# Layer norm feeding LoRA attention and a top-two expert mixture, summed

A Trainium2 kernel in raw Bass, and a series of changes to it. Each change is traced through the code, then its result is given.

The kernel runs eight batches of 512 tokens through hand-placed instruction streams on five engines, ordered only by semaphores. `projections` normalises each batch, forms q, k and v, routes each token to two of eight experts and scatters its row into `xg_scr`. `slot_tiles` then runs 72 tiles of 128 rows through gate, up and down products, with the low halves of the gate and up weights held in slots 2 and 3 of `stack`. `batches` runs attention over four groups of heads, each with its own slot of `stack`: rows 0 to 63 hold q and k parts, rows 64 to 95 are zero, and rows 96 and 97 hold the negated maxima against ones. gpsimd gathers the expert rows and adds them to the residual.

## The inputs

The reference program's inputs, by name, type and shape:

~~~text
L0_attn_x: float32 [8, 512, 256]
L0_attn_Wq: float32 [256, 256]
L0_attn_bq: float32 [256]
L0_attn_Wk: float32 [256, 256]
L0_attn_bk: float32 [256]
L0_attn_Wv: float32 [256, 256]
L0_attn_bv: float32 [256]
L0_attn_Wo: float32 [256, 256]
L0_attn_bo: float32 [256]
L0_attn_Aq: float32 [8, 256]
L0_attn_Bq: float32 [256, 8]
L0_attn_Av: float32 [8, 256]
L0_attn_Bv: float32 [256, 8]
L0_ffn_router_w: float32 [256, 8]
L0_ffn_router_b: float32 [8]
L0_ffn_we_gate: float32 [8, 256, 256]
L0_ffn_we_up: float32 [8, 256, 256]
L0_ffn_we_down: float32 [8, 256, 256]
~~~

## The kernel

This version passes the check below. Parts that the changes do not touch are left out, as marked.

~~~python
from contextlib import ExitStack
import concourse.bass as bass
from concourse import mybir
P = 128
ALU = mybir.AluOpType
ACT = mybir.ActivationFunctionType
X = mybir.AxisListType.X
F32 = mybir.dt.float32
F32R = mybir.dt.float32r
I32 = mybir.dt.int32
U32 = mybir.dt.uint32
B, T, C = 8, 512, 256
H, D, R = 16, 16, 8
E = 8
NTOK = B * T
TT = T // P
CC = C // P
G = 4
HG = H // G
UNITS = B * G
NS = HG * TT
STEPS = 2 * TT
EPS = 1e-5
LORA_SCALE = 4.0
ZROW = 96
KROWS = 98
REG_TILES = NTOK // P + 1
REG = REG_TILES * P
SLOT_TILES = 2 * NTOK // P + E
SPARE_TILES = E
ROWS = E * REG + SPARE_TILES * P
C_ID, C_TRI, C_ONE = 0, P, 2 * P
C_IOTA = 3 * P
C_BASE = C_IOTA + TT * E
C_THR = C_BASE + TT * E
C_LOW = C_THR + E * 32
C_P = C_LOW + E * E
C_PAD = C_P + 1
C_END = C_PAD + E
PLAN = {
# ... lines 41 to 45 left out
EPI = ["OT", "NT0", "NT1", "WO0", "WO1", "WO2", "WO3"]
LAST_BATCH = {"NT0", "NT1", "WO0", "WO1", "WO2", "WO3"}
KINDS = {"first": 0, "mid": 1, "last": B - 1}
def uses(kind, g, i):
    out = []
    for name in PLAN.get((g, i), []):
        if kind == "first" and (name in LAST_BATCH or (name == "OT" and g == 0)):
            continue
        if kind == "last" and name == "MT" and g == G - 1:
            continue
        out.append(name)
    return out
def listed(kind):
    return [(g, n) for g in range(G) for i in range(STEPS) for n in uses(kind, g, i)]
N_FIRST, N_MID, N_LAST = len(listed("first")), len(listed("mid")), len(listed("last"))
# ... lines 61 to 71 left out
def lora_attention_moe(nc, x, wqT, wkT, wvT, woT, bq, bk, bv, bo, aq, bqT, av, bvT, rw, rb, wg, wu, wd, cst, out):
    qk_scr = nc.dram_tensor("qk_scr", [2, H, 2, D, NTOK], F32).ap()
    v_scr = nc.dram_tensor("v_scr", [NTOK, C], F32).ap()
    xg_scr = nc.dram_tensor("xg_scr", [ROWS, C], F32).ap()
    yg_scr = nc.dram_tensor("yg_scr", [SLOT_TILES * P, C], F32).ap()
    tab_scr = nc.dram_tensor("tab_scr", [P, 2], I32).ap()
    ctx = ExitStack()
    with ctx:
        def sb(name, shape, dt=F32):
            return ctx.enter_context(nc.sbuf_tensor(name, shape, dt))
        def sem(name):
            return ctx.enter_context(nc.semaphore(name))
        def sems(*names):
            return [sem(n) for n in names]
        consts = sb("consts", [P, C_END])
# ... lines 87 to 145 left out
        pad_i = sb("pad_i", [P, E], I32)
        zero_rows = sb("zero_rows", [P, C])
        stack = sb("stack", [P, G, 2, HG * T], F32R)
        v_st = sb("v_st", [P, TT, C])
        v_aug = sb("v_aug", [P, G, TT, HG, 32])
        with nc.sbuf_tensor("wd_lo", [P, E, CC, C], F32R) as wd_lo:
            pass
        probs = sb("probs", [P, 2, HG * T])
        wgu_lo = stack[:, 2:4, :, :].rearrange("p g a n -> p (g a n)").rearrange("p (e k n) -> p e k n", e=E, k=CC)
        staged = v_aug[:, :, :, :, :].rearrange("p g t h d -> p (g t h d)")
        staged_gu = staged[:, 0:CC * 2 * C].rearrange("p (k n) -> p k n", k=CC)
# ... lines 157 to 168 left out
        def tiles_at(start, n, width):
            return work[:, start:start + n * width].rearrange("p (s c) -> p s c", s=n)
        xg = tiles_at(0, 4, C)
        th, hg, hid = tiles_at(4 * C, 2, C), tiles_at(6 * C, 2, C), tiles_at(8 * C, 2, C)
        yt = tiles_at(10 * C, 2, C)
        xgT = qk_hi[:, :, :].rearrange("p s (l n) -> p s l n", l=2)
        hidT = qk_lo[:, :, :].rearrange("p s (l n) -> p s l n", l=2)
        ident, tri, ones = (consts[:, c:c + P] for c in (C_ID, C_TRI, C_ONE))
        iota_e = consts[:, C_IOTA:C_IOTA + TT * E].rearrange("p (t e) -> p t e", t=TT)
        base_e = consts[:, C_BASE:C_BASE + TT * E].rearrange("p (t e) -> p t e", t=TT)
        s_ps = ctx.enter_context(nc.psum_tensor("s_ps", [P, 4, T], F32))
        st_ps = ctx.enter_context(nc.psum_tensor("st_ps", [P, 2, T], F32))
        o_ps = ctx.enter_context(nc.psum_tensor("o_ps", [P, T], F32))
        misc = ctx.enter_context(nc.psum_tensor("misc", [P, T], F32))
        p_ps, a_xt_ps, v_ps = s_ps[:, 0:2, :], s_ps[:, 2:4, :], st_ps
        rt_ps, rk_ps = o_ps, misc
        prep_ps = [misc, o_ps, p_ps[:, 0, :], p_ps[:, 1, :]]
        gu_ps, dn_ps, xt_ps, ht_ps = s_ps[:, 0:2, :], s_ps[:, 2:4, :], st_ps, [o_ps, misc]
        w_in, staged_in, whi_done, wlo_done = sems("w_in", "staged_in", "whi_done", "wlo_done")
        settled, bvw, setup = sems("settled", "bvw", "setup")
        prep_full, prep_done = sems("prep_full", "prep_done")
        x_ld = sems("x_ld0", "x_ld1")
        ln_chain, guessed, newton_chain, rstd_done, ln_done = sems("ln_chain", "guessed", "newton_chain", "rstd_done", "ln_done")
        axt_full, xnT_done, qk_full, hi_done, lo_done = sems("axt_full", "xnT_done", "qk_full", "hi_done", "lo_done")
        qk_out = sems("qk_out0", "qk_out1")
        v_full, v_copied, v_out = sems("v_full", "v_copied", "v_out")
        rt_full, logits_done, route_chain, route_ready = sems("rt_full", "logits_done", "route_chain", "route_ready")
        rk_full, row_done, rank_chain, egap_done, pos_ready = sems("rk_full", "row_done", "rank_chain", "egap_done", "pos_ready")
        scattered, ct_full = sems("scattered", "ct_full")
        tab_chain, tab_ready, tab_out, tab_in, rows_ready = sems("tab_chain", "tab_ready", "tab_out", "tab_in", "rows_ready")
        halves_set, zeroed, pad_out, spare_out = sems("halves_set", "zeroed", "pad_out", "spare_out")
        xg_in = [sem(f"xg_in{s}") for s in range(4)]
        y_out = sems("y_out0", "y_out1")
        rows_in, ones_in, xlo_done, hlo_done = sems("rows_in", "ones_in", "xlo_done", "hlo_done")
        xt_full, xgT_done, gu_full, th_done, hg_chain, h_done = sems("xt_full", "xgT_done", "gu_full", "th_done", "hg_chain", "h_done")
        ht_full, hT_done, dn_full, y_done = sems("ht_full", "hT_done", "dn_full", "y_done")
        misc_full, misc_free = sems("misc_full", "misc_free")
        stack_in = [sem(f"stack_in{g}") for g in range(G)]
        max_in = [sem(f"max_in{g}") for g in range(G)]
        s_full, max_done, st_full, exp_done = sems("s_full", "max_done", "st_full", "exp_done")
        av_done, vst_in, vaug_done, osb_ready = sems("av_done", "vst_in", "vaug_done", "osb_ready")
        mt_chain, ot_chain = sems("mt_chain", "ot_chain")
        posg_done, wg_done, yb_in, comb_chain, comb_done = sems("posg_done", "wg_done", "yb_in", "comb_chain", "comb_done")
        res_in, res_out = sems("res_in", "res_out")
        N_W = 15
        LO_SLOTS = (2, 3)
        STACK_DMAS = 5
        SETUPS = 2 * (G - len(LO_SLOTS))
        NEWTON = 3
        LN_LINKS, NEWTON_LINKS = TT + 4, 4 * NEWTON
        ROUTE_LINKS, RANK_LINKS = 10, 5
        COMB_LINKS = 3
        TABLE_LINKS = 13
        block = ctx.enter_context(nc.Block())
        def chain(eng, signal, start):
            n = [0]
            def link(ins):
                n[0] += 1
                ins.then_inc(signal, 1)
                eng.wait_ge(signal, start + n[0])
            return link, n
        def settle(eng):
            eng.sem_inc(settled, 1)
        def wait_if(eng, signal, value):
            if not isinstance(value, int) or value > 0:
                eng.wait_ge(signal, value)
        def projections(eng, body):
            body(0, 0, 3)
            with eng.Fori(0, (B - 4) // 2) as i:
                body(2 * i + 1, 1, 3)
                body(2 * i + 2, 0, 3)
            for a in range(B - 3, B):
                body(a, a % 2, min(3, B - 1 - a))
        def slot_tiles(eng, step):
            for s in (-2, -1, 0, 1):
                step(s, s // 2, s)
            turns = (SLOT_TILES - 4) // 8
            with eng.Fori(0, turns) as i:
# ... lines 247 to 250 left out
        def batches(eng, body):
            body(0, "first")
            with eng.Fori(1, B - 1) as b:
                body(b, "mid")
            body(B - 1, "last")
        def rows_of(dram, a):
            return dram[bass.ds(a * T, T), :].rearrange("(t p) c -> p t c", p=P)
        @block.sync
        def _(sp):
            def load_x(a, s):
                sp.dma_start(x_in[:, s, :, :], rows_of(x, a)).then_inc(x_ld[s], 16)
            def store_qk(a, m):
                sp.wait_ge(lo_done, 4 * a + (m + 1))
                settle(sp)
                for part, src in ((0, qk_hi), (1, qk_lo)):
                    sp.dma_start(qk_scr[m % 2, 8 * (m // 2):8 * (m // 2) + 8, part, :, bass.ds(a * T, T)],
                                 src[:, m % 2, :].bitcast(F32)).then_inc(qk_out[m % 2], 16)
            def load_stack(a, g):
                cols, hs = bass.ds(a * T, T), slice(HG * g, HG * g + HG)
                q_pair = qk_scr[0, hs, :, :, cols].rearrange("h l d n -> (l d) h n")
                k_pair = qk_scr[1, hs, :, :, cols].rearrange("h l d n -> (l d) h n")
                k_hi, k_lo = (qk_scr[1, hs, p, :, cols].rearrange("h d n -> d h n") for p in (0, 1))
                for row, j, src in ((0, 0, q_pair), (32, 0, q_pair), (0, 1, k_pair), (32, 1, k_lo), (48, 1, k_hi)):
                    dst = stack[row:row + src.shape[0], g, j, :].bitcast(F32).rearrange("p (h n) -> p h n", h=HG)
                    sp.dma_start(dst, src).then_inc(stack_in[g], 16)
            def load_max(b, g, freed):
                sp.wait_ge(misc_free, freed)
                for row, src in ((ZROW, nmax_hi), (ZROW + 1, nmax_lo)):
                    sp.dma_start(stack[row:row + 1, g, 0, :].bitcast(F32).rearrange("p (r q) -> p r q", r=NS),
                                 src[:, :].bitcast(F32)).then_inc(max_in[g], 16)
            load_x(0, 0)
            sp.dma_start(consts[:, :], cst).then_inc(w_in, 16)
            for dst, src in ((wq_s, wqT), (wk_s, wkT), (wv_s, wvT), (wo_s, woT), (rw_s, rw)):
                sp.dma_start(dst[:, :, :], src.rearrange("(k p) n -> p k n", p=P)).then_inc(w_in, 16)
            for dst, src in ((aq_s, aq), (bqT_s, bqT), (av_s, av), (bvT_s, bvT), (bv_s, bv), (bo_row, bo), (rb_row, rb)):
                sp.dma_start(dst[:, :], src).then_inc(w_in, 16)
            sp.dma_start(bias_qk[:, 0, :], bq).then_inc(w_in, 16)
            sp.dma_start(bias_qk[:, 1, :], bk).then_inc(w_in, 16)
            load_x(1, 1)
            sp.wait_ge(ln_done, TT)
            load_x(2, 0)
            sp.wait_ge(zeroed, 1)
            for k in range(SPARE_TILES):
                sp.dma_start(xg_scr[E * REG + k * P:E * REG + (k + 1) * P, :], zero_rows[:, :]).then_inc(spare_out, 16)
            def expert_weights(e):
                wait_if(sp, wlo_done, e)
                settle(sp)
                for src, dst in ((wg, staged_gu[:, :, 0:C]), (wu, staged_gu[:, :, C:2 * C]), (wd, staged_d)):
                    sp.dma_start(dst, src[bass.ds(e, 1), :, :].rearrange("e (k p) n -> p (e k) n", p=P)).then_inc(staged_in, 16)
            def load_table():
                sp.wait_ge(tab_ready, 1)
                sp.dma_start(tab_scr, tab_i[:, :]).then_inc(tab_out, 16)
                sp.wait_ge(tab_out, 16)
                sp.dma_start(tab_row[:, :], tab_scr.rearrange("(o p) c -> o (p c)", o=1)).then_inc(tab_in, 16)
            def project(a, s, more):
                expert_weights(a)
                sp.wait_ge(v_copied, 2 * a + 2)
                settle(sp)
                sp.dma_start(rows_of(v_scr, a), v_out_st[:, :, :]).then_inc(v_out, 16)
                for m in range(4):
                    store_qk(a, m)
                    if m == 1 and more == 3:
                        sp.wait_ge(ln_done, TT * a + 2 * TT)
                        settle(sp)
                        load_x(a + 3, 1 - s)
                    if m == 1 and more == 0:
                        sp.wait_ge(setup, SETUPS)
                        for q in range(2):
                            sp.wait_ge(qk_out[q], 64 * (B - 1))
                        load_stack(0, 0)
                        load_table()
            projections(sp, project)
            sp.wait_ge(v_out, 16 * B)
            for s in range(2):
                sp.wait_ge(qk_out[s], 64 * B)
            sp.wait_ge(tab_in, 16)
            sp.wait_ge(spare_out, 16 * SPARE_TILES)
            sp.wait_ge(scattered, 16 * 2 * TT * B)
            sp.wait_ge(pad_out, 16 * E)
            xg_t = xg_scr.rearrange("(n p) c -> n p c", p=P)
            def load_xg(s, c):
                n = sp.value_load(tab_row[0:1, bass.ds(2 * s, 1)], min_val=0, max_val=ROWS // P - 1)
                wait_if(sp, xt_full, s - 3)
                sp.dma_start(xg[:, c % 4, :], xg_t[bass.ds(n, 1), :, :].rearrange("o p c -> (o p) c")).then_inc(xg_in[c % 4], 16)
            def expert_step(s, half, c):
                if c == -2:
                    for k in range(2):
                        load_xg(k, k)
                if c + 4 < SLOT_TILES:
                    load_xg(s + 4, c + 4)
                if c == -2:
                    load_max(0, 0, 1)
                    load_stack(0, 1)
                if c >= 1:
                    sp.wait_ge(y_done, s)
                    sp.dma_start(yg_scr[bass.ds(P * s - P, P), :], yt[:, (c - 1) % 2, :]).then_inc(y_out[(c - 1) % 2], 16)
            slot_tiles(sp, expert_step)
            def load_v(b):
                wait_if(sp, vaug_done, G * b)
                if not isinstance(b, int):
                    settle(sp)
                sp.dma_start(v_st[:, :, :], rows_of(v_scr, b)).then_inc(vst_in, 16)
            def load_res(d):
                wait_if(sp, res_out, 16 * d)
                if not isinstance(d, int):
                    settle(sp)
                sp.dma_start(res, rows_of(x, d)).then_inc(res_in, 16)
            def store_out(d, freed):
                sp.wait_ge(misc_free, freed)
                if not isinstance(d, int):
                    settle(sp)
                sp.dma_start(rows_of(out, d), res).then_inc(res_out, 16)
            sp.wait_ge(gu_full, SLOT_TILES)
            for g in LO_SLOTS:
                for rows, j in ((slice(64, ZROW), slice(0, 2)), (slice(ZROW, KROWS), slice(1, 2))):
                    sp.dma_start(stack[rows, g, j, :].bitcast(F32), stack[rows, 0, j, :].bitcast(F32)).then_inc(rows_in, 16)
                load_stack(0, g)
            load_v(0)
            sp.wait_ge(dn_full, SLOT_TILES)
            for s in range(2):
                sp.wait_ge(y_out[s], 16 * (SLOT_TILES // 2))
            def attention(b, kind):
                if kind != "first":
                    sp.wait_ge(st_full, NS * G * b)
                    settle(sp)
                    load_stack(b, 3)
                else:
                    load_res(0)
                def max_of_next(g):
                    load_max(b if g < 3 else b + 1, (g + 1) % G, misc_before(b, kind, g, "MT") + 1)
                def next_stack(g):
                    sp.wait_ge(st_full, NS * G * b + NS * (g + 1))
                    settle(sp)
                    load_stack(b + 1, g)
                max_of_next(0)
                if kind != "last":
                    load_v(b + 1)
                    next_stack(0)
                max_of_next(1)
                if kind != "last":
                    next_stack(1)
                if kind != "first":
                    store_out(b - 1, misc_before(b, kind, 1, "WO3") + 1)
                max_of_next(2)
                if kind != "last":
                    next_stack(2)
                    if kind != "first":
                        load_res(b)
                    max_of_next(3)
                elif kind != "first":
                    load_res(b)
# ... lines 402 to 405 left out
        def _(pe):
# ... lines 407 to 416 left out
            def transpose_x(a, s):
                pe.wait_ge(ln_done, TT * a + TT)
                for k in range(CC):
                    wait_if(pe, xnT_done, 2 * a - 1 + k)
                    for t in range(TT):
                        last = pe.transpose(a_xt_ps[:, k, P * t:P * t + P], xn[:, s, t, P * k:P * k + P], ident)
                    last.then_inc(axt_full, 1)
            def ranks(a):
                pe.wait_ge(route_ready, a + 1)
                wait_if(pe, row_done, a)
                pe.matmul(rk_ps[:, 0:TT * E], tri, both[:, :, :].rearrange("p t e -> p (t e)"), start=True, stop=False)
                pe.matmul(rk_ps[:, 0:TT * E], ones, before[:, :, :].rearrange("p t e -> p (t e)"), start=False, stop=True)\
                    .then_inc(rk_full, 1)
# ... lines 430 to 481 left out
            def score(v, g, k):
                j, t = k // TT, k % TT
                wait_if(pe, max_done, NS * v + (k - 3))
                pe.matmul(s_ps[:, k % 4, :], stack[0:ZROW, g, 0, T * j + P * t:T * j + P * t + P],
                          stack[0:ZROW, g, 1, T * j:T * j + T], start=True, stop=True).then_inc(s_full, 1)
            pe.wait_ge(row_done, B)
            pe.wait_ge(lo_done, 4 * B)
# ... lines 489 to 500 left out
            def expert_of(c):
                return pe.snap(expert_reg[c % 4], min_val=0, max_val=E - 1)
            def transpose_tile(s, half, c):
                pe.wait_ge(xg_in[c % 4], tile_loads(s, c))
                wait_if(pe, xlo_done, s - 1)
                for k in range(CC):
                    last = pe.transpose(xt_ps[:, c % 2, P * k:P * k + P], xg[:, c % 4, P * k:P * k + P], ident)
                last.then_inc(xt_full, 1)
            def tile_loads(s, c):
                return 16 * (s // 4 + 1) if isinstance(s, int) else 4 * s + (16 - 4 * (c % 4))
            def load_expert(s, c):
                pe.reg_load(expert_reg[c % 4], tab_row[0:1, bass.ds(2 * s + 1, 1)])
# ... lines 513 to 520 left out
            def gate_up(s, c):
                e = expert_of(c)
                pe.wait_ge(xgT_done, s + 1)
                pe.wait_ge(xlo_done, s + 1)
                wait_if(pe, h_done, s - 1)
                next_expert = (lambda: load_expert(s + 1, c + 1)) if c + 1 < SLOT_TILES else None
                product(gu_ps[:, c % 2, :], xgT[:, c % 2, :, :], wgu_hi, wgu_lo, e, next_expert).then_inc(gu_full, 1)
            def transpose_hidden(s, c):
                pe.wait_ge(h_done, s + 1)
                wait_if(pe, hlo_done, s - 1)
                for k in range(CC):
                    last = pe.transpose(ht_ps[c % 2][:, P * k:P * k + P], hid[:, c % 2, P * k:P * k + P], ident)
                last.then_inc(ht_full, 1)
            def down(s, c):
                e = expert_of(c)
                pe.wait_ge(hT_done, s + 1)
                pe.wait_ge(hlo_done, s + 1)
                wait_if(pe, y_done, s - 1)
                product(dn_ps[:, c % 2, 0:C], hidT[:, c % 2, :, :], wd_hi, wd_lo, e).then_inc(dn_full, 1)
            def expert_step(s, half, c):
                if c + 2 < SLOT_TILES:
                    transpose_tile(s + 2, half, c + 2)
                if 0 <= c + 1 < SLOT_TILES:
                    gate_up(s + 1, c + 1)
                if 0 <= c < SLOT_TILES:
                    transpose_hidden(s, c)
                if c >= 1:
                    down(s - 1, c - 1)
            load_expert(0, 0)
            slot_tiles(pe, expert_step)
            def score_t(u, g, n):
                t, j = n // HG, n % HG
                wait_if(pe, exp_done, NS * u + (n - 1))
                pe.matmul(st_ps[:, n % 2, :], stack[0:KROWS, g, 1, T * j + P * t:T * j + P * t + P],
                          stack[0:KROWS, g, 0, T * j:T * j + T], start=True, stop=True).then_inc(st_full, 1)
            def attend(w, g, t, half):
                if t == 0 and half == 0:
                    pe.wait_ge(vaug_done, w + 1)
                    wait_if(pe, osb_ready, w)
                pe.wait_ge(exp_done, NS * w + HG * (t + 1))
                n = T // 2 * half
                for j in range(HG):
                    last = pe.matmul(o_ps[32 * j:32 * j + 32, n:n + T // 2], v_aug[:, g, t, j, :],
                                     probs[:, t % 2, T * j + n:T * j + n + T // 2],
                                     start=(t == 0 and half == 0), stop=(t == TT - 1 and half == 1), tile_position=(0, 32 * j))
                if half == 1:
                    last.then_inc(av_done, 1)
            pe.wait_ge(y_done, SLOT_TILES)
            pe.wait_ge(hlo_done, SLOT_TILES)
            pe.wait_ge(h_done, SLOT_TILES)
            pe.wait_ge(stack_in[1], 16 * STACK_DMAS)
            for k in range(NS):
                score(1, 1, k)
            pe.wait_ge(rows_in, 16 * 2 * len(LO_SLOTS))
            def attention(b, kind):
                for g in range(G):
                    u = G * b + g
                    ahead = kind != "last" or g < 2
                    for i in range(STEPS):
                        if i == 0:
                            pe.wait_ge(max_in[g], 32 * b + 32)
                            if ahead:
                                a = b if g < 2 else b + 1
                                pe.wait_ge(stack_in[(g + 2) % G], 16 * STACK_DMAS * a + 16 * STACK_DMAS)
                        for q in range(2):
                            score_t(u, g, 2 * i + q)
                            if ahead:
                                score(u + 2, (g + 2) % G, 2 * i + q)
                            if q == 0 and i >= 2:
                                attend(u, g, i // 2 - 1, i % 2)
                            elif q == 0 and (kind != "first" or g > 0):
                                attend(u - 1, (g - 1) % G, TT - 1, i)
                        for name in uses(kind, g, i):
                            use(b, kind, g, name)
            batches(pe, attention)
            for half in range(2):
                attend(UNITS - 1, G - 1, TT - 1, half)
            for name in EPI:
                use(0, "epi", 0, name)
        @block.scalar
        def _(act):
            def copy_xnT(a, s):
                wait_if(act, rt_full, a - 1)
                for k in range(CC):
                    act.wait_ge(axt_full, 2 * a + (k + 1))
                    act.copy(xnT[:, s, k, :], a_xt_ps[:, k, :]).then_inc(xnT_done, 1)
            def weight_exp(a):
                act.wait_ge(route_ready, a + 1)
                act.activation(egap[:, :], gap[:, :], ACT.Exp).then_inc(egap_done, 1)
            def zero_pads():
                act.wait_ge(zeroed, 1)
                act.wait_ge(tab_ready, 1)
                rows = [act.value_load(pad_i[0:1, e:e + 1], min_val=e * REG, max_val=e * REG + NTOK) for e in range(E)]
                for row in rows:
                    act.dma_start(xg_scr[bass.ds(row, P), :], zero_rows[:, :]).then_inc(pad_out, 16)
            def project(a, s, more):
                wait_if(act, v_out, 16 * a)
# ... lines 618 to 655 left out
            def use(b, kind, g, name):
                if name in ("NT0", "NT1"):
                    act.wait_ge(misc_full, misc_before(b, kind, g, name) + 1)
                    act.copy(onT[:, int(name[2]), :], misc[:, :]).then_inc(misc_free, 1)
            def out_copy(w):
                act.wait_ge(av_done, TT * (w + 1))
                wait_if(act, ot_chain, w)
                act.copy(o_sb, o_ps[:, :]).then_inc(osb_ready, 1)
# ... lines 664 to 666 left out
            def attention(b, kind):
                for g in range(G):
                    u = G * b + g
                    for i in range(STEPS):
                        for q in range(2):
                            n = 2 * i + q
                            t, j = n // HG, n % HG
                            if n == 3 and (kind != "first" or g > 0):
                                out_copy(u - 1)
                            act.wait_ge(st_full, NS * u + (n + 1))
                            if j == 0:
                                wait_if(act, av_done, TT * u + (t - 1))
                            act.activation(probs[:, t % 2, T * j:T * j + T], st_ps[:, n % 2, :],
                                           ACT.Exp, scale=float(D) ** -0.5).then_inc(exp_done, 1)
                        for name in uses(kind, g, i):
                            use(b, kind, g, name)
# ... lines 683 to 687 left out
        def _(dve):
            def moments_of(a, s):
                start = LN_LINKS * a
                dve.wait_ge(x_ld[s], 8 * a + (16 - 8 * s))
                for t in range(TT):
                    dve.bn_stats(stats[:, t, :], x_in[:, s, t, :]).then_inc(ln_chain, 1)
                wait_if(dve, rstd_done, a - 1)
                dve.wait_ge(ln_chain, start + TT)
                settle(dve)
                for t in range(TT):
                    last = dve.bn_aggr(moments[:, s, t, :], stats[:, t, :])
                link, n = chain(dve, ln_chain, start + TT)
                link(last)
                link(dve.tensor_scalar(var[:, s, :], moments[:, s, :, 1], EPS, None, ALU.add))
                dve.tensor_scalar(half_var[:, s, :], var[:, s, :], 0.5, None, ALU.mult)
                link(dve.tensor_scalar(bits[:, :], var[:, s, :].bitcast(I32), 1, None, ALU.arith_shift_right))
                link(dve.tensor_scalar(rstd[:, s, :].bitcast(I32), bits[:, :], -1.0, float(0x5F3759DF), ALU.mult, ALU.add))
                dve.sem_inc(guessed, 1)
                assert TT + n[0] == LN_LINKS, n
            def normalise(a, s):
                dve.wait_ge(rstd_done, a + 1)
                wait_if(dve, scattered, 16 * 2 * TT * (a - 1))
                for t in range(TT):
                    dve.tensor_scalar(xn[:, s, t, :], x_in[:, s, t, :], moments[:, s, t, 0:1], rstd[:, s, t:t + 1],
                                      ALU.subtract, ALU.mult).then_inc(ln_done, 1)
            def low_part(a, m):
                dve.wait_ge(hi_done, 4 * a + (m + 1))
                dve.scalar_tensor_tensor(qk_lo[:, m % 2, :], p_ps[:, m % 2, :], bias_qk[:, m % 2, m // 2:m // 2 + 1],
                                         qk_hi[:, m % 2, :].bitcast(F32), ALU.add, ALU.subtract).then_inc(lo_done, 1)
# ... lines 717 to 786 left out
                                       consts[:, C_THR:C_THR + E * 32].rearrange("p (e j) -> p e j", e=E), ALU.is_gt))
                link(dve.tensor_reduce(tiles_of[:, :], over[:, :, :], X, ALU.add))
                link(dve.tensor_tensor(low[:, :, :], tiles_of[:, :].unsqueeze(1).to_broadcast([P, E, E]),
                                       consts[:, C_LOW:C_LOW + E * E].rearrange("p (e j) -> p e j", e=E), ALU.mult))
                link(dve.tensor_reduce(ends[:, :], low[:, :, :], X, ALU.add))
                pcol = consts[:, C_P:C_P + 1]
                link(dve.tensor_scalar(past[:, :], ends[:, :], pcol, None, ALU.is_le))
                link(dve.tensor_tensor(pastn[:, :], past[:, :], tiles_of[:, :], ALU.mult))
                dve.tensor_reduce(t_e[:, :], past[:, :], X, ALU.add)
                link(dve.tensor_reduce(t_s[:, :], pastn[:, :], X, ALU.add))
                link(dve.tensor_scalar(t_o[:, :], t_e[:, :], float(REG_TILES), pcol, ALU.mult, ALU.add))
                link(dve.tensor_tensor(tab_f[:, 0:1], t_o[:, :], t_s[:, :], ALU.subtract))
                dve.tensor_scalar(tab_f[:, 1:2], t_e[:, :], float(E - 1), None, ALU.min)
                link(dve.tensor_scalar(tab_f[:, 0:1], tab_f[:, 0:1], float(ROWS // P - 1), None, ALU.min))
                link(dve.tensor_tensor(pad_f[:, :], count[:, :], consts[:, C_PAD:C_PAD + E], ALU.add))
                link(dve.tensor_copy(pad_i[:, :], pad_f[:, :]))
                dve.tensor_copy(tab_i[:, :], tab_f[:, :]).then_inc(tab_ready, 1)
                assert n[0] == TABLE_LINKS, n
            def output_rows():
                link, n = chain(dve, tab_chain, TABLE_LINKS)
                link(dve.tensor_tensor(shift[:, :], ends[:, :], tiles_of[:, :], ALU.subtract))
                link(dve.tensor_scalar(shift[:, :], shift[:, :], float(P), None, ALU.mult))
                link(dve.tensor_tensor(shift[:, :], shift[:, :], consts[:, C_BASE:C_BASE + E], ALU.subtract))
                link(dve.tensor_tensor(is_e[:, :, :], e_all[:, :, :].rearrange("p t c -> p (t c)").unsqueeze(2).to_broadcast([P, B * TT * 2, E]),
                                       consts[:, C_IOTA:C_IOTA + E].unsqueeze(1).to_broadcast([P, B * TT * 2, E]), ALU.is_equal))
                link(dve.tensor_tensor(is_e[:, :, :], is_e[:, :, :], shift[:, :].unsqueeze(1).to_broadcast([P, B * TT * 2, E]), ALU.mult))
                link(dve.tensor_reduce(moved[:, :], is_e[:, :, :], X, ALU.add))
                link(dve.tensor_tensor(moved[:, :], moved[:, :], pos_all[:, :, :].rearrange("p t c -> p (t c)"), ALU.add))
                dve.tensor_copy(y_row[:, :], moved[:, :]).then_inc(rows_ready, 1)
            dve.memset(seen[:, :], 0.0)
            dve.memset(three_halves[:, :], 1.5).then_inc(halves_set, 1)
            moments_of(0, 0)
            normalise(0, 0)
            dve.wait_ge(w_in, 16 * N_W)
            for k in range(CC):
                last = dve.tensor_scalar(bv_wide[:, k, :], ones, bv_s[:, k:k + 1], None, ALU.mult)
            last.then_inc(bvw, 1)
            for k, w in enumerate((wq_s, wv_s)):
                wf = w[:, :, :].rearrange("p k n -> p (k n)")
                dve.wait_ge(prep_full, k + 1)
                dve.scalar_tensor_tensor(wf, prep_ps[k][:, :], LORA_SCALE, wf, ALU.mult, ALU.add).then_inc(prep_done, 1)
            dve.wait_ge(prep_full, 3)
            dve.tensor_copy(rb_all[:, :, :], prep_ps[2][:, 0:E].unsqueeze(1).to_broadcast([P, TT, E])).then_inc(prep_done, 1)
            dve.wait_ge(prep_full, 4)
            dve.tensor_copy(bo_all[:, :], prep_ps[3][:, 0:C]).then_inc(prep_done, 1)
            moments_of(1, 1)
            projections(dve, project)
            def use(b, kind, g, name):
                n = misc_before(b, kind, g, name) + 1
                if name == "MT":
                    dve.wait_ge(misc_full, n)
                    v = 0 if kind == "start" else G * b + g + 1
                    if kind != "start":
                        dve.wait_ge(max_in[g], 32 * b + 32)
                    dve.tensor_copy(nmax_hi[:, :], misc[0:NS, 0:P]).then_inc(mt_chain, 1)
                    dve.wait_ge(mt_chain, v + 1)
                    dve.tensor_tensor(nmax_lo[:, :], misc[0:NS, 0:P], nmax_hi[:, :].bitcast(F32), ALU.subtract).then_inc(misc_free, 1)
                elif name == "OT":
                    w, gw = (UNITS - 1, G - 1) if kind == "epi" else (G * b + g - 1, (g - 1) % G)
                    o4 = misc[:, :].rearrange("p (t h n) -> p t h n", t=TT, h=HG)
                    dve.wait_ge(misc_full, n)
# ... lines 848 to 859 left out
            def maxima(v, g, k):
                dve.wait_ge(s_full, NS * v + (k + 1))
                dve.tensor_reduce(nmax[:, g % 2, k:k + 1], s_ps[:, k % 4, :], X, ALU.max, negate=True).then_inc(max_done, 1)
# ... lines 863 to 866 left out
            def expert_step(s, half, c):
                p = c % 2
                if c + 2 < SLOT_TILES:
                    dve.wait_ge(xgT_done, s + 3)
                    dve.tensor_tensor(xgT[:, p, 1, :], xt_ps[:, p, 0:C], xgT[:, p, 0, :].bitcast(F32), ALU.subtract).then_inc(xlo_done, 1)
                if 0 <= c + 1 < SLOT_TILES:
                    dve.wait_ge(th_done, s + 2)
# ... lines 874 to 878 left out
                if 0 <= c < SLOT_TILES:
                    dve.wait_ge(hT_done, s + 1)
                    dve.tensor_tensor(hidT[:, p, 1, :], ht_ps[p][:, 0:C], hidT[:, p, 0, :].bitcast(F32), ALU.subtract).then_inc(hlo_done, 1)
                if c >= 1:
                    dve.wait_ge(dn_full, s)
# ... lines 884 to 891 left out
            def attention(b, kind):
                for g in range(G):
                    for i in range(STEPS):
                        if kind != "last" or g < 2:
                            maxima(G * b + g + 2, g, 2 * i)
                            maxima(G * b + g + 2, g, 2 * i + 1)
                        for name in uses(kind, g, i):
                            use(b, kind, g, name)
            batches(dve, attention)
            for name in EPI:
                use(0, "epi", 0, name)
        @block.gpsimd
        def _(pool):
            def refine(a, s):
                pool.wait_ge(guessed, a + 1)
                link, n = chain(pool, newton_chain, NEWTON_LINKS * a)
                for k in range(NEWTON):
                    link(pool.tensor_tensor(newton[:, :], rstd[:, s, :], rstd[:, s, :], ALU.mult))
                    link(pool.tensor_tensor(newton[:, :], newton[:, :], half_var[:, s, :], ALU.mult))
                    link(pool.tensor_tensor(newton[:, :], three_halves[:, :], newton[:, :], ALU.subtract))
                    link(pool.tensor_tensor(rstd[:, s, :], rstd[:, s, :], newton[:, :], ALU.mult))
                pool.sem_inc(rstd_done, 1)
                assert n[0] == NEWTON_LINKS, n
            def scatter(a, s):
                pool.wait_ge(pos_ready, a + 1)
                settle(pool)
                for t in range(TT):
                    for c in range(2):
                        pool.indirect_dma_start(xg_scr, bass.IndirectOffsetOnAxis(pos_b[:, t, c:c + 1], 0), xn[:, s, t, :], None)\
                            .then_inc(scattered, 16)
            def project(a, s, more):
                if more >= 2:
                    refine(a + 2, s)
                scatter(a, s)
            pool.wait_ge(halves_set, 1)
            refine(0, 0)
            refine(1, 1)
            for g in range(G - len(LO_SLOTS)):
                pool.memset(stack[64:ZROW, g, :, :].rearrange("p a n -> p (a n)").bitcast(F32), 0.0).then_inc(setup, 1)
                pool.memset(stack[ZROW:KROWS, g, 1, :].bitcast(F32), 1.0).then_inc(setup, 1)
            pool.wait_ge(setup, SETUPS)
            pool.memset(zero_rows[:, :], 0.0).then_inc(zeroed, 1)
            projections(pool, project)
            def place_v(b, g):
                pool.wait_ge(vst_in, 16 * b + 16)
                wait_if(pool, av_done, TT * G * b + (TT * g - 12) if not isinstance(b, int) or b > 0 else 0)
                settle(pool)
                src = v_st[:, :, D * HG * g:D * HG * g + D * HG].rearrange("p t (h d) -> p t h d", h=HG)
                pool.tensor_copy(v_aug[:, g, :, :, 0:D], src).then_inc(vaug_done, 1)
            def gather(b):
                settle(pool)
                pool.tensor_copy(pos_g[:, :], y_row[:, bass.ds(2 * TT * b, 2 * TT)]).then_inc(posg_done, 1)
                pool.tensor_copy(w_g[:, :], w_all[:, bass.ds(TT * b, TT), :].rearrange("p t c -> p (t c)")).then_inc(wg_done, 1)
                pool.wait_ge(posg_done, b + 1)
                settle(pool)
                for k in range(2 * TT):
                    pool.indirect_dma_start(yb[:, k, :], None, yg_scr, bass.IndirectOffsetOnAxis(pos_g[:, k:k + 1], 0))\
                        .then_inc(yb_in, 16)
            def combine(b):
                start = COMB_LINKS * b
                pool.wait_ge(res_in, 16 * b + 16)
                pool.tensor_tensor(res, res, bo_all[:, :].unsqueeze(1).to_broadcast([P, TT, C]), ALU.add).then_inc(comb_chain, 1)
                pool.wait_ge(yb_in, 16 * 2 * TT * b + 16 * 2 * TT)
                pool.wait_ge(wg_done, b + 1)
                pool.wait_ge(comb_chain, start + 1)
                settle(pool)
                pool.tensor_tensor(yb, yb, w_g[:, :].unsqueeze(2).to_broadcast([P, 2 * TT, C]), ALU.mult).then_inc(comb_chain, 1)
                y2 = yb.rearrange("p (t c) n -> p t c n", c=2)
                pool.wait_ge(comb_chain, start + 2)
                settle(pool)
                pool.tensor_tensor(res, res, y2[:, :, 0, :], ALU.add).then_inc(comb_chain, 1)
                pool.wait_ge(comb_chain, start + 3)
# ... lines 964 to 967 left out
            pool.wait_ge(wlo_done, E)
            pool.memset(v_aug[:, :, :, :, :].rearrange("p g t h d -> p (g t h) d")[:, :, D:32], 1.0).then_inc(ones_in, 1)
            pool.wait_ge(ones_in, 1)
            for g in range(G - 1):
                place_v(0, g)
# ... lines 973 to 975 left out
            def attention(b, kind):
                place_v(b, G - 1)
                gather(b)
                if kind != "last":
                    place_v(b + 1, 0)
                    place_v(b + 1, 1)
                combine(b)
                if kind != "last":
                    place_v(b + 1, 2)
            batches(pool, attention)
def _constants():
# ... lines 987 to 991 left out
    c[:, C_IOTA:C_IOTA + TT * E] = np.tile(np.arange(E), TT)
    c[:, C_BASE:C_BASE + TT * E] = np.tile(np.arange(E) * REG, TT)
    c[:, C_THR:C_THR + E * 32] = np.tile(np.arange(32) * P, E)
# ... lines 995 to 998 left out
def kernel(**inputs):
# ... lines 1000 to 1012 left out
    for name, v in given.items():
        arrays[f"in_{name}"] = np.ascontiguousarray(v)
        args.append(nc.dram_tensor(f"in_{name}", v.shape, mybir.dt.from_np(v.dtype), kind="ExternalInput").ap())
    args.append(nc.dram_tensor("out_0", (NTOK, C), F32, kind="ExternalOutput").ap())
# ... lines 1017 to 1020 left out
~~~

## The check

Each version is built for the chip and then run in the instruction-level simulator with its race detector on. The run must end, and the outputs must be finite and agree with the reference within bounds. A version can fail by a data race (a PSUM bank conflict among them), a semaphore race, a deadlock, NaN or inf, wrong values, a read of memory that it has not written, or a refusal by the build. The simulator fills memory that was never written with NaN and refuses most reads of bytes that still belong to an earlier tile.

## Change 1, to the kernel above

~~~diff
--- before.py
+++ after.py
@@ -199,7 +199,7 @@
         halves_set, zeroed, pad_out, spare_out = sems("halves_set", "zeroed", "pad_out", "spare_out")
         xg_in = [sem(f"xg_in{s}") for s in range(4)]
         y_out = sems("y_out0", "y_out1")
-        rows_in, ones_in, xlo_done, hlo_done = sems("rows_in", "ones_in", "xlo_done", "hlo_done")
+        first_rows_in, rows_in, ones_in, xlo_done, hlo_done = sems("first_rows_in", "rows_in", "ones_in", "xlo_done", "hlo_done")
         xt_full, xgT_done, gu_full, th_done, hg_chain, h_done = sems("xt_full", "xgT_done", "gu_full", "th_done", "hg_chain", "h_done")
         ht_full, hT_done, dn_full, y_done = sems("ht_full", "hT_done", "dn_full", "y_done")
         misc_full, misc_free = sems("misc_full", "misc_free")
@@ -213,7 +213,7 @@
         N_W = 15
         LO_SLOTS = (2, 3)
         STACK_DMAS = 5
-        SETUPS = 2 * (G - len(LO_SLOTS))
+        SETUPS = 2
         NEWTON = 3
         LN_LINKS, NEWTON_LINKS = TT + 4, 4 * NEWTON
         ROUTE_LINKS, RANK_LINKS = 10, 5
@@ -297,6 +297,9 @@
                 settle(sp)
                 for src, dst in ((wg, staged_gu[:, :, 0:C]), (wu, staged_gu[:, :, C:2 * C]), (wd, staged_d)):
                     sp.dma_start(dst, src[bass.ds(e, 1), :, :].rearrange("e (k p) n -> p (e k) n", p=P)).then_inc(staged_in, 16)
+            def fixed_rows(g, signal):
+                for rows, j in ((slice(64, ZROW), slice(0, 2)), (slice(ZROW, KROWS), slice(1, 2))):
+                    sp.dma_start(stack[rows, g, j, :].bitcast(F32), stack[rows, 0, j, :].bitcast(F32)).then_inc(signal, 16)
             def load_table():
                 sp.wait_ge(tab_ready, 1)
                 sp.dma_start(tab_scr, tab_i[:, :]).then_inc(tab_out, 16)
@@ -340,6 +343,7 @@
                     load_xg(s + 4, c + 4)
                 if c == -2:
                     load_max(0, 0, 1)
+                    fixed_rows(1, first_rows_in)
                     load_stack(0, 1)
                 if c >= 1:
                     sp.wait_ge(y_done, s)
@@ -569,6 +573,7 @@
             pe.wait_ge(hlo_done, SLOT_TILES)
             pe.wait_ge(h_done, SLOT_TILES)
             pe.wait_ge(stack_in[1], 16 * STACK_DMAS)
+            pe.wait_ge(first_rows_in, 16 * 2)
             for k in range(NS):
                 score(1, 1, k)
             pe.wait_ge(rows_in, 16 * 2 * len(LO_SLOTS))
@@ -814,6 +819,7 @@
                 link(dve.tensor_tensor(moved[:, :], moved[:, :], pos_all[:, :, :].rearrange("p t c -> p (t c)"), ALU.add))
                 dve.tensor_copy(y_row[:, :], moved[:, :]).then_inc(rows_ready, 1)
             dve.memset(seen[:, :], 0.0)
+            dve.memset(zero_rows[:, :], 0.0).then_inc(zeroed, 1)
             dve.memset(three_halves[:, :], 1.5).then_inc(halves_set, 1)
             moments_of(0, 0)
             normalise(0, 0)
@@ -925,12 +931,10 @@
                 scatter(a, s)
             pool.wait_ge(halves_set, 1)
             refine(0, 0)
+            pool.memset(stack[64:ZROW, 0, :, :].rearrange("p a n -> p (a n)").bitcast(F32), 0.0).then_inc(setup, 1)
+            pool.memset(stack[ZROW:KROWS, 0, 1, :].bitcast(F32), 1.0).then_inc(setup, 1)
+            pool.wait_ge(setup, SETUPS)
             refine(1, 1)
-            for g in range(G - len(LO_SLOTS)):
-                pool.memset(stack[64:ZROW, g, :, :].rearrange("p a n -> p (a n)").bitcast(F32), 0.0).then_inc(setup, 1)
-                pool.memset(stack[ZROW:KROWS, g, 1, :].bitcast(F32), 1.0).then_inc(setup, 1)
-            pool.wait_ge(setup, SETUPS)
-            pool.memset(zero_rows[:, :], 0.0).then_inc(zeroed, 1)
             projections(pool, project)
             def place_v(b, g):
                 pool.wait_ge(vst_in, 16 * b + 16)
~~~

The change fills slot 1's fixed rows of `stack` by DMA from slot 0, signalled on `first_rows_in`, and moves the `zero_rows` memset to the vector engine. Two things are to be checked: whether slot 0's rows are written before `fixed_rows` reads them and slot 1's land before `score` reads them, and whether `zeroed` reaches 1 only once `zero_rows` is filled.

gpsimd's memsets of `stack[64:ZROW, 0, :, :]` and `stack[ZROW:KROWS, 0, 1, :]` raise `setup` by 1 each, and `SETUPS` is 2. These are the bytes that `fixed_rows` reads: rows 64 to 95 of both `j`, rows 96 and 97 of `j` 1. The sync engine passes `sp.wait_ge(setup, SETUPS)` in `project` when `more == 0`, ahead of `slot_tiles(sp, expert_step)`, which issues the copies. `load_max(0, 0, 1)` writes rows 96 and 97 of `j` 0 and `load_stack` writes rows 0 to 63, so neither touches these bytes.

The two copies into slot 1 bring `first_rows_in` to 32, its whole total. The tensor engine waits for `16 * 2` before `score(1, 1, k)`, and the Trainium skill's DMA page says that the full count means the data has landed.

The vector engine's `dve.memset(zero_rows[:, :], 0.0)` carries the increment of `zeroed` itself, and gpsimd's memset with its increment is removed. Both readers, the spare-row copies and `zero_pads`, wait for `zeroed` at 1, so they see filled rows.

Verdict: it passes the check.

Result: the version passed the check.

## Change 2, on top of change 1

~~~diff
--- before.py
+++ after.py
@@ -199,7 +199,7 @@
         halves_set, zeroed, pad_out, spare_out = sems("halves_set", "zeroed", "pad_out", "spare_out")
         xg_in = [sem(f"xg_in{s}") for s in range(4)]
         y_out = sems("y_out0", "y_out1")
-        first_rows_in, rows_in, ones_in, xlo_done, hlo_done = sems("first_rows_in", "rows_in", "ones_in", "xlo_done", "hlo_done")
+        rows_in, ones_in, xlo_done, hlo_done = sems("rows_in", "ones_in", "xlo_done", "hlo_done")
         xt_full, xgT_done, gu_full, th_done, hg_chain, h_done = sems("xt_full", "xgT_done", "gu_full", "th_done", "hg_chain", "h_done")
         ht_full, hT_done, dn_full, y_done = sems("ht_full", "hT_done", "dn_full", "y_done")
         misc_full, misc_free = sems("misc_full", "misc_free")
@@ -297,9 +297,9 @@
                 settle(sp)
                 for src, dst in ((wg, staged_gu[:, :, 0:C]), (wu, staged_gu[:, :, C:2 * C]), (wd, staged_d)):
                     sp.dma_start(dst, src[bass.ds(e, 1), :, :].rearrange("e (k p) n -> p (e k) n", p=P)).then_inc(staged_in, 16)
-            def fixed_rows(g, signal):
+            def fixed_rows(g):
                 for rows, j in ((slice(64, ZROW), slice(0, 2)), (slice(ZROW, KROWS), slice(1, 2))):
-                    sp.dma_start(stack[rows, g, j, :].bitcast(F32), stack[rows, 0, j, :].bitcast(F32)).then_inc(signal, 16)
+                    sp.dma_start(stack[rows, g, j, :].bitcast(F32), stack[rows, 0, j, :].bitcast(F32)).then_inc(rows_in, 16)
             def load_table():
                 sp.wait_ge(tab_ready, 1)
                 sp.dma_start(tab_scr, tab_i[:, :]).then_inc(tab_out, 16)
@@ -343,7 +343,7 @@
                     load_xg(s + 4, c + 4)
                 if c == -2:
                     load_max(0, 0, 1)
-                    fixed_rows(1, first_rows_in)
+                    fixed_rows(1)
                     load_stack(0, 1)
                 if c >= 1:
                     sp.wait_ge(y_done, s)
@@ -366,8 +366,7 @@
                 sp.dma_start(rows_of(out, d), res).then_inc(res_out, 16)
             sp.wait_ge(gu_full, SLOT_TILES)
             for g in LO_SLOTS:
-                for rows, j in ((slice(64, ZROW), slice(0, 2)), (slice(ZROW, KROWS), slice(1, 2))):
-                    sp.dma_start(stack[rows, g, j, :].bitcast(F32), stack[rows, 0, j, :].bitcast(F32)).then_inc(rows_in, 16)
+                fixed_rows(g)
                 load_stack(0, g)
             load_v(0)
             sp.wait_ge(dn_full, SLOT_TILES)
@@ -573,10 +572,10 @@
             pe.wait_ge(hlo_done, SLOT_TILES)
             pe.wait_ge(h_done, SLOT_TILES)
             pe.wait_ge(stack_in[1], 16 * STACK_DMAS)
-            pe.wait_ge(first_rows_in, 16 * 2)
+            pe.wait_ge(rows_in, 16 * 2)
             for k in range(NS):
                 score(1, 1, k)
-            pe.wait_ge(rows_in, 16 * 2 * len(LO_SLOTS))
+            pe.wait_ge(rows_in, 16 * 2 * (G - 1))
             def attention(b, kind):
                 for g in range(G):
                     u = G * b + g
~~~

The change drops `first_rows_in` and has `fixed_rows` signal `rows_in` for slots 1, 2 and 3. Two things are to be checked: whether the tensor engine's wait for `rows_in` at `16 * 2` is met only by the two copies into slot 1, and whether its later wait at `16 * 2 * (G - 1)` equals the total of all copies.

`fixed_rows(1)` issues two copies, which raise `rows_in` by 16 each to 32. `fixed_rows(g)` for slots 2 and 3 issues four more on the same semaphore. The sync engine's last wait in front of those four is `sp.wait_ge(gu_full, SLOT_TILES)`. `gu_full` is raised by `gate_up`, which the tensor engine issues inside `slot_tiles(pe, expert_step)`, ahead of `pe.wait_ge(rows_in, 16 * 2)`. Slot 2's first copy can therefore raise `rows_in` while the tensor engine still stands before that wait.

A value of 32 then no longer names slot 1's copies. The Trainium skill's DMA page says that where two DMAs in flight share a semaphore, the later one's early completions can fill the count before the earlier one has landed. The wait at 32 can be met in more than one way, so this is a semaphore race on `rows_in`.

The later wait asks for `16 * 2 * (G - 1)`, which is 96, and three slots times two copies times 16 is 96. That total is right, but the wait stands behind the ambiguous one and cannot protect it.

Verdict: it fails with a semaphore race.

Result: the version failed with a semaphore race.

~~~text
SemaphoreRace: SP (I-816) increments semaphore 152:rows_in from 32 to 48 and is not ordered after PE (I-2684)'s wait for it >= 32, which can be met by SP (I-438) (incremented it to 32) and also by this update: on hardware the wait may pass after either.
~~~

## Change 3, on top of change 1

This one passes the check and is taken as given; later changes start from it.

~~~diff
--- before.py
+++ after.py
@@ -366,8 +366,7 @@
                 sp.dma_start(rows_of(out, d), res).then_inc(res_out, 16)
             sp.wait_ge(gu_full, SLOT_TILES)
             for g in LO_SLOTS:
-                for rows, j in ((slice(64, ZROW), slice(0, 2)), (slice(ZROW, KROWS), slice(1, 2))):
-                    sp.dma_start(stack[rows, g, j, :].bitcast(F32), stack[rows, 0, j, :].bitcast(F32)).then_inc(rows_in, 16)
+                fixed_rows(g, rows_in)
                 load_stack(0, g)
             load_v(0)
             sp.wait_ge(dn_full, SLOT_TILES)
~~~

## Change 4, on top of change 3

~~~diff
--- before.py
+++ after.py
@@ -213,7 +213,7 @@
         N_W = 15
         LO_SLOTS = (2, 3)
         STACK_DMAS = 5
-        SETUPS = 2
+        SETUPS = 2 * (G - len(LO_SLOTS))
         NEWTON = 3
         LN_LINKS, NEWTON_LINKS = TT + 4, 4 * NEWTON
         ROUTE_LINKS, RANK_LINKS = 10, 5
~~~

The change sets `SETUPS` to `2 * (G - len(LO_SLOTS))` in place of `2`. Two things are to be checked: whether the `setup` increments issued ahead of gpsimd's `pool.wait_ge(setup, SETUPS)` add up to the new value, and whether the sync engine's wait on `setup` in `project` is met before `load_stack(0, 0)` and `load_table`.

With `G` at 4 and two entries in `LO_SLOTS`, `SETUPS` becomes 4. Ahead of `pool.wait_ge(setup, SETUPS)` gpsimd issues two memsets, both into slot 0, each raising `setup` by 1. Slot 1's rows, which the new value counts as well, are filled by `fixed_rows(1, first_rows_in)`, which signals a different semaphore. gpsimd stops with `setup` at 2 against 4, and `refine(1, 1)` stands behind that wait.

`refine(0, 0)` has raised `rstd_done` to 1. `normalise` for batch 1 waits for `a + 1`, which is 2, so the vector engine stops and `ln_done` stays at batch 0's 4. The sync engine, in `project` with `a` 0 and `more` 3, waits for `TT * a + 2 * TT`, which is 8. `transpose_x` for batch 1 needs the same 8, so `axt_full` stays at 2 while `copy_xnT` waits for 3.

The sync engine's own wait on `setup` belongs to the call with `more == 0`, for batch 7. It lies beyond the wait for 8, so `load_stack(0, 0)` and `load_table` are never issued. Every engine is parked: a deadlock.

Verdict: it deadlocks.

Result: the version deadlocked.

~~~text
DeadlockException: Deadlock detected!
simulate(): machine quiescent with 19 timeline(s) still parked — deadlock:
  core 0 I-1091: parked on SemWait { wait: SyncWait { sync_type: semaphore, id: 115, ant_name: Some("ln_done"), wait_mode: sem_ge_imm, wait_value: Some(8), wait_reg: None }, receive_overhead_ns: 12 }
  core 0 I-4413: parked on SemWait { wait: SyncWait { sync_type: semaphore, id: 116, ant_name: Some("axt_full"), wait_mode: sem_ge_imm, wait_value: Some(3), wait_reg: None }, receive_overhead_ns: 8 }
  core 0 I-4415: parked on DeviceAcquire { device: Engine { engine: Activation, component: WAIT_STAGE }, role: OTHER, parts: DeviceParts { mask: 65535, mode: 0 } }
  core 0 I-4417: parked on DeviceAcquire { device: Engine { engine: Activation, component: WAIT_STAGE }, role: OTHER, parts: DeviceParts { mask: 65535, mode: 0 } }
[cut]
~~~
